# A change to a kernel

A Trainium2 kernel in raw Bass. Each change is traced through the code before it is run; then its result is given, and at the end why.

## The inputs

From the reference program:

~~~python
kernel_name = 'mk_seq_postln_d1_jaxref_r4_9f0d09'
~~~

The reference program's inputs, by name, type and shape:

~~~text
L0_attn_query: float32 [16, 512, 256]
L0_attn_wq: float32 [256, 256]
L0_attn_wk: float32 [256, 256]
L0_attn_wv: float32 [256, 256]
L0_attn_wo: float32 [256, 256]
L0_attn_Aq: float32 [256, 8]
L0_attn_Bq: float32 [8, 256]
L0_attn_Av: float32 [256, 8]
L0_attn_Bv: float32 [8, 256]
L0_ffn_W_exp: float32 [256, 1024]
L0_ffn_b_exp: float32 [1024]
L0_ffn_up_weights: float32 [10, 512, 2, 2]
L0_ffn_up_bias: float32 [1024]
L0_ffn_down_weights: float32 [10, 512, 2, 2]
L0_ffn_W_con: float32 [1024, 256]
L0_ffn_b_con: float32 [256]
L0_ffn_down_bias: float32 [256]
~~~

## The kernel

This version passes the check below. Parts that the changes do not touch are left out, as marked.

~~~python
import concourse.bass as bass
from concourse import mybir
from contextlib import ExitStack
FP32 = mybir.dt.float32
BF16 = mybir.dt.bfloat16
F32R = mybir.dt.float32r
ALU = mybir.AluOpType
ACT = mybir.ActivationFunctionType
AX = mybir.AxisListType
B, T, D = 16, 512, 256
H, DH = 16, 16
HID = 1024
P = 128
NT = T // P
KD = D // P
NHT = HID // P
GH = 4
NG = H // GH
UG = 5
NU = NG * UG
LEAD = 8
R = 8
HP = H // 2
GP = GH // 2
ROWS = P // 2
NK = 3 * DH
NM = 2
EPS = 1e-5
LORA = 4.0
SCALE = 0.25
STAGES_IN = 7
STAGES_X = 3
NPAIR = HID // 2
DMA = 16
SETUP_UNITS = (
# ... lines 36 to 40 left out
SCALED = {"XU": "XUA", "XD": "XDA"}
def finish():
    y, z = B - 2, B - 1
    def all_of(kind, b, *ns):
        return [(kind, b, n) for n in ns]
    def second(b, n):
        return [("W2B", b, n), ("W2E", b, n)]
    return (
        all_of("GE", y, 0) + all_of("PV", z, 3) + all_of("OE", z, 3) + all_of("RAW", z, 3) +
        all_of("W1", y, 5, 6) + all_of("HI", y, 0) + all_of("W1", y, 7) + all_of("LO", y, 0, 1) +
        all_of("GE", y, 1) + all_of("SMOC", z, 1) + all_of("ON", z, 0) +
        all_of("BIAS", y, 0, 1) + all_of("XRES", z, 0, 1) + all_of("W2", y, 0, 1, 2) + all_of("HI", y, 1) +
        all_of("RCP", z, 1) + all_of("REC", z, 1) + all_of("RB", z, 1) + all_of("LO", y, 2, 3) +
        second(y, 0) + second(y, 1) + all_of("ON", z, 1) +
        all_of("WO", z, 0) + all_of("LNS", z, 0) + all_of("WO", z, 1) + all_of("LNS", z, 1) +
        second(y, 2) + all_of("LNA", z, 0) + all_of("W2", y, 3) + second(y, 3) +
        all_of("LNB", z, 0, 1) + all_of("XT", z, 0, 1) + all_of("LNS", y, 2, 3) + all_of("LNA", y, 1) +
        all_of("W1", z, 0, 1) + all_of("LNB", y, 2, 3) + [("OUT", y, 0)] + all_of("W1", z, 2, 3) +
        all_of("GE", z, 0) + all_of("BIAS", z, 0, 1) + all_of("W1", z, 4) + all_of("HI", z, 0) +
        all_of("LO", z, 0, 1) + all_of("W1", z, 5, 6, 7) + all_of("GE", z, 1) + all_of("W2", z, 0, 1, 2) +
        all_of("HI", z, 1) + all_of("LO", z, 2, 3) + second(z, 0) + second(z, 1) + all_of("LNS", z, 2) +
        second(z, 2) + all_of("W2", z, 3) + second(z, 3) + all_of("LNS", z, 3) + all_of("LNA", z, 1) +
        all_of("LNB", z, 2, 3) + [("OUT", z, 0)])
def steps(i, static):
    if static and i >= B:
        return finish() if i == B else []
    out = []
    def put(kind, b, n=0, top=B):
        if not static or 0 <= b < top:
            out.append((kind, b, n))
    def gemm(kind, b, n):
        put(kind, b, n)
        if kind == "W2":
            put("W2B", b, n)
            put("W2E", b, n)
        if kind in ("MT", "PV"):
            put({"MT": "MOUT", "PV": "OE"}[kind], b, n)
    def early(p):
        if p == 0:
            put("FILL", i, 3)
            if static and i == -1:
                gemm("QK", 0, 0)
            gemm("QK", i + 1, 1)
            for n in range(5, 8):
                gemm("W1", i - 2, n)
        elif p == 1:
            put("PV", i - 1, 3)
            gemm("MT", i, 1)
            put("OE", i - 1, 3)
            gemm("QK", i + 1, 2)
            put("HIGH", i + 1, 0)
            put("LOW", i + 1, 0)
            put("RAW", i - 1, 3)
            put("MROW", i, 1)
            put("SMOC", i - 1, 1)
            put("QKH", i + 1, 0)
            put("BIAS", i - 2, 0)
        elif p == 2:
            gemm("QK", i + 1, 3)
            put("RCP", i - 1, 1)
            put("QKL", i + 1, 0)
            put("REC", i - 1, 1)
            if not static or i >= 0:
                gemm("V", i + 1, 0)
            put("HI", i - 2, 1)
        elif p == 3:
            put("HIGH", i + 1, 1)
            put("LOW", i + 1, 1)
            if static and i == -1:
                put("WV", 0)
                gemm("V", 0, 0)
            gemm("V", i + 1, 1)
            put("LO", i - 2, 2)
            put("LO", i - 2, 3)
            put("QKH", i + 1, 1)
            gemm("W2", i - 2, 0)
            gemm("W2", i - 2, 1)
            put("BIAS", i - 2, 1)
            put("XRES", i - 1, 1)
        elif p == 4:
            put("QKL", i + 1, 1)
            gemm("PV", i, 0)
            gemm("MT", i, 2)
            put("ON", i - 1, 1)
            put("MROW", i, 2)
            put("FILL", i + 1, 0)
            if static and i == -1:
                put("FILL", 0, 1)
            put("RAW", i, 0)
        elif p == 5:
            gemm("WO", i - 1, 0)
            put("LNS", i - 1, 0)
            gemm("WO", i - 1, 1)
        elif p == 6:
            put("W2", i - 2, 2)
            put("W2B", i - 2, 2)
            gemm("MT", i, 3)
            put("W2E", i - 2, 2)
            gemm("W2", i - 2, 3)
            put("LNA", i - 1, 0)
            put("MROW", i, 3)
        elif p == 7:
            gemm("PV", i, 1)
            if not static or i >= 0:
                put("FILL", i + 1, 1)
            put("RAW", i, 1)
            gemm("XT", i - 1, 0)
            gemm("XT", i - 1, 1)
        elif p == 8:
            put("SMOC", i, 0)
            for n in range(4):
                gemm("W1", i - 1, n)
        else:
            gemm("W1", i - 1, 4)
            gemm("QK", i + 2, 0)
            if not static or i >= 0:
                gemm("MT", i + 1, 0)
            put("MROW", i + 1, 0)
            if static and i == -1:
                put("FILL", 0, 2)
            gemm("PV", i, 2)
            put("RCP", i, 0)
            put("REC", i, 0)
            put("RB", i, 0)
    def between(p):
        if p == 6:
            put("LNB", i - 1, 0)
            put("LNB", i - 1, 1)
        elif p == 8 and static and i == -1:
            gemm("MT", 0, 0)
    def late(p):
        if p == 0:
            put("ROPE", i + 1, 0)
            put("GE", i - 2, 1)
        elif p == 1:
            put("XRES", i - 1, 0)
            put("VC", i)
        elif p == 2:
            put("ROPE", i + 1, 1)
            put("RB", i - 1, 1)
        elif p == 4:
            put("LNS", i - 2, 2)
            put("XTL", i + 2, 0, B + 1)
        elif p == 5:
            put("LNS", i - 1, 1)
        elif p == 6:
            put("XHI", i + 2, 0, B + 1)
        elif p == 7:
            put("LNS", i - 2, 3)
            if not static or i >= 0:
                put("FILL", i + 1, 2)
        elif p == 8:
            if not static or i < B - 1:
                put("GE", i - 1, 0)
        elif p == 9:
            put("RAW", i, 2)
            put("LNB", i - 2, 2)
            put("LNB", i - 2, 3)
            put("OUT", i - 2)
            if not static or i < B - 1:
                put("HI", i - 1, 0)
    def last(p):
        if p == 0:
            put("LO", i - 2, 1)
        elif p == 2:
            put("ON", i - 1, 0)
        elif p == 7:
            put("XLO", i + 2, 0, B + 1)
        elif p == 8:
            put("LNA", i - 2, 1)
        elif p == 9:
            if not static or i < B - 1:
                put("LO", i - 1, 0)
    for p in range(NU // 2):
        early(p)
        for when, at, kind, first, count in SETUP_UNITS:
            if static and (i, p) == (when, at) and kind in SCALED:
                for k in range(first, first + count):
                    out.append((SCALED[kind], 0, k))
# ... lines 220 to 230 left out
        for when, at, kind, first, count in SETUP_UNITS:
            if static and (i, p) == (when, at):
                for k in range(first, first + count):
                    out.append((kind, 0, k))
    return out
ST_BANK = [m % 4 for m in range(2 * NU)]
ST_BEFORE = [max(k - 2 * NU * (k >= m) for k in range(2 * NU) if ST_BANK[k] == ST_BANK[m])
             for m in range(2 * NU)]
PER = {"PV": NG, "QK": 4, "V": 2, "MT": NG, "WO": 2, "XT": KD, "W1": NHT, "W2": NT, "UM": NHT, "UT": 4, "DM": NHT}
RING = 4
def tiles(order):
    return [(kind, b, n, r) for kind, b, n in order if kind in PER or kind == "S" for r in range(1 + (kind == "S"))]
SHARED = [(kind, b - 5, n, r) for kind, b, n, r in tiles(steps(5, True))]
TURN = [(kind, n) for kind, _, n, _ in SHARED].index(("W1", 1)) + 1
BANK = {(kind, n, r): (k + (-len(SHARED) % RING) * (k >= TURN)) % RING for k, (kind, _, n, r) in enumerate(SHARED)}
EARLY = sum((tiles(steps(i, True)) for i in (-1, 0, 1, 2)), [])
FIRST = {tile: (k - len(EARLY)) % RING for k, tile in enumerate(EARLY)}
HELD = {"W2B": "W2", "W2E": "W2", "OE": "PV"}
def bank(kind, b, n, r=0):
    kind = HELD.get(kind, kind)
    if isinstance(b, int) and (kind, b, n, r) in FIRST:
        return FIRST[kind, b, n, r]
    return BANK[kind, n, r]
def layer(nc, xT_d, x_d, wqk_d, wv_d, lora_d, wo_d, wexpT_d, upin_d, dnin_d, wx_d, bx_d, wcon_d,
          bout_d, cs_d, ident_d, mask_d, out_d):
    ctx = ExitStack()
    with ctx:
        def sb(name, shape, dt=FP32):
            return ctx.enter_context(nc.sbuf_tensor(name, shape, dt))
        def pb(name, shape, dt=FP32):
            return ctx.enter_context(nc.psum_tensor(name, shape, dt))
        def sem(name):
            return ctx.enter_context(nc.semaphore(name))
# ... lines 264 to 271 left out
        rot_hi = sb("rot_hi", [P, 2, T], F32R)
        v_new = sb("v_new", [P, NT, D])
        v_aug = sb("v_aug", [P, NT, H, 2 * DH])
        o_raw = sb("o_raw", [P, T])
# ... lines 276 to 281 left out
        with ExitStack() as before_g_hi0:
            setup = before_g_hi0.enter_context(nc.sbuf_tensor("setup", [P, P + 32], FP32))
        g_hi0 = sb("g_hi0", [P, NHT // 2, T], F32R)
        with ExitStack() as before_g_lo:
            gact = before_g_lo.enter_context(nc.sbuf_tensor("gact", [P, NHT, T], FP32))
# ... lines 287 to 310 left out
        with ExitStack() as before_w2:
            win_dn = before_w2.enter_context(nc.sbuf_tensor("win_dn", [P, 2, HID], FP32))
        w2_hi = sb("w2_hi", [P, NHT, D], F32R)
        with ExitStack() as before_w2_lo:
            con = before_w2_lo.enter_context(nc.sbuf_tensor("con", [P, NHT, D], FP32))
        w2_lo = sb("w2_lo", [P, NHT, D], F32R)
        x1T_hi, x1T_lo = x1T[:, 0, :, :], x1T[:, 1, :, :]
        g_hi = [g_hi0[:, :, :], x1T[:, :, :, :].rearrange("p a k t -> p (a k) t")]
        tmp_x = win_dn[:, 0, :].rearrange("p (n x c) -> p n x c", n=2, x=2)
        ga = gact[:, :, :].rearrange("p a c -> p (a c)")
        mat = [[ga[:, (2 * k + j) * HID:(2 * k + j + 1) * HID] for j in range(2)]
               for k in range(2)]
        mat = [[two[m % 2] for m in range(STAGES_IN)] for two in mat]
        mat[1][-1] = win_dn[:, 1, :]
        wqk = pT[:, 0, :].rearrange("p (k c) -> p k c", k=KD)
        wv = pT[:, 1, 0:KD * D].rearrange("p (k c) -> p k c", k=KD)
        lora = pT[0:R, 2, :].rearrange("p (a c) -> p a c", a=4)
        mask = pT[:, 3, 0:2 * P]
        b_out = pT[:, 3, T:2 * T].rearrange("p (a c) -> p a c", a=2)
        o_flat = o_c[:, :, :].rearrange("p a c -> p (a c)")
        y_flat = y[:, :, :].rearrange("p a c -> p (a c)")
        win = [[o_flat, y_flat], [win_dn[:, 0, :], win_dn[:, 1, :]]]
        half_up = (y, x_res)
        tile_up = [half_up[t // 4][:, t % 4, :] for t in range(NHT)]
        tile_dn = [con[:, t, :] for t in range(NHT)]
        xT = r_b
        ps_t = pb("ps_t", [P, 4, T])
        ps_m = pb("ps_m", [P, RING, T])
        ps_lora = [ps_t[:, n, 0:D] for n in range(4)]
        qk_scr = nc.dram_tensor("qk_scr", (B, 2, 3, DH, H, T), FP32, kind="Internal").ap()
        o_scr = nc.dram_tensor("o_scr", (B, NG, P, T), FP32, kind="Internal").ap()
        m_scr = nc.dram_tensor("m_scr", (B, NG, NM, GH * NT, P), FP32, kind="Internal").ap()
        r_scr = nc.dram_tensor("r_scr", (B, 2, 8, T), FP32, kind="Internal").ap()
        xT_in = sem("xT_in")
        xres_in = [sem(f"xres{n}_in") for n in range(2)]
        st_done, exp_done, mask_done = sem("st_done"), sem("exp_done"), sem("mask_done")
        s_done, max_done, mhi_done = sem("s_done"), sem("max_done"), sem("m_hi_done")
        raw_out = sem("raw_out")
        sm_in, rcp_done, rec_out = sem("sm_in"), sem("rcp_done"), sem("rec_out")
        oc_in = [sem(f"oc{n}_in") for n in range(2)]
        rb_in, on_done = [sem(f"rb{n}_in") for n in range(2)], sem("on_done")
        xh_done, xl_done, x1h_done = sem("xT_hi_done"), sem("xT_lo_done"), sem("x1T_hi_done")
        mrow_out, mrow_in = sem("mrow_out"), sem("mrow_in")
        done = {k: sem(f"{k}_done") for k in PER}
        evac = {k: sem(f"{k}_evac") for k in PER}
        evac_w1 = [sem("W1_evac_act"), sem("W1_evac_dve")]
        rope_done, high_done, low_done = sem("rope_done"), sem("rot_hi_done"), sem("rot_lo_done")
        qkh_out, qkl_out, ones = sem("qk_hi_out"), sem("qk_lo_out"), sem("ones")
        fill = [sem(f"fill{g}") for g in range(NG)]
        vcopy = sem("vcopy")
        st6 = [sem("ln1_stats"), sem("ln2_stats")]
        mv2 = [sem("ln1_mv"), sem("ln2_mv")]
        ve1 = [sem("ln1_ve"), sem("ln2_ve")]
        pw1 = [sem("ln1_pow"), sem("ln2_pow")]
        lnd = [sem("ln1_done"), sem("ln2_done")]
        ghi_done, glo_done = sem("g_hi_done"), [sem(f"g_lo{half}_done") for half in range(2)]
        w2h_done = sem("w2_hi_done")
        x1b_done, gelu_done, out_sent = sem("x1b_done"), sem("gelu_done"), sem("out_sent")
        c_in, wx_in, c_ready = sem("c_in"), sem("wx_in"), sem("c_ready")
        w_in = [sem("wqk_in"), sem("wv_in")]
        lo_in, cs_in, wz_in = sem("lora_in"), sem("cos_in"), sem("w_con_in")
        we_in = [sem(f"w_exp{k}_in") for k in range(2)]
        lora_mm, lora_add = sem("lora_mm"), sem("lora_add")
        win_in = [[sem(f"{w}_w{half}_in") for half in range(2)] for w in ("up", "down")]
        bf = [sem("up_stage"), sem("down_stage")]
        bx = [sem("up_cross"), sem("down_cross")]
        bt = [sem("up_products"), sem("down_products")]
        bb = sem("bias_stage")
        w_hi, w_lo = sem("w_hi"), sem("w_lo")
        w1h_done = sem("w1_hi_done")
        pool_c = sem("pool_c")
        passed = {nc.sync: sem("sp_passed"), nc.vector: sem("dve_passed"), nc.gpsimd: sem("pool_passed")}
        FILLN = 4 * DMA
        N_WX = 2
        block = ctx.enter_context(nc.Block())
        def each(eng, one):
            for i in (-1, 0, 1, 2):
                for s in steps(i, True):
                    one(s)
            with eng.Fori(3, B - 1) as i:
                for s in steps(i, False):
                    one(s)
            for i in (B - 1, B, B + 1):
                for s in steps(i, True):
                    one(s)
        def rotates_on(b):
            return nc.vector if isinstance(b, int) and b == 0 else nc.gpsimd
        def rotate(eng, b, n):
            eng.wait_ge(evac["QK"], 4 * b + 2 * n + 2)
            eng.tensor_tensor(rot[:, n, 0, :], rot[:, n, 0, :], rope_in[:, 0, :], ALU.subtract)
            eng.tensor_tensor(rot[:, n, 1, :], rot[:, n, 1, :], rope_in[:, 1, :], ALU.add)\
                .then_inc(rope_done, 1)
        def high_of(b, n):
            return x1T_hi if isinstance(b, int) and (b, n) == (0, 1) else rot_hi[:, :, :]
        def lows_on(b, j):
            return nc.vector if j > 1 or (isinstance(b, int) and b >= B - 2) else nc.gpsimd
        def low_parts(eng, b, j):
            half, part = j // 2, slice(2 * (j % 2), 2 * (j % 2) + 2)
            g = gact[:, 2 * j:2 * j + 2, :]
            eng.wait_ge(ghi_done, 4 * b + j + 1)
            eng.tensor_tensor(g_lo[:, 2 * j:2 * j + 2, :], g, g_hi[half][:, part, :].bitcast(FP32), ALU.subtract)\
               .then_inc(glo_done[half], 1)
        def rot_low(eng, b, n):
            eng.wait_ge(high_done, 2 * b + n + 1)
            eng.tensor_tensor(rot[:, n, :, :], rot[:, n, :, :], high_of(b, n).bitcast(FP32),
                              ALU.subtract).then_inc(low_done, 1)
        def x_low(eng, b):
            eng.wait_ge(xh_done, b + 1)
            eng.tensor_tensor(xT_lo[:, :, :], xT[:, :, :], xT_hi[:, :, :].bitcast(FP32),
                              ALU.subtract).then_inc(xl_done, 1)
        def wait(eng, s, value):
            if isinstance(value, int) and value <= 0:
                return
            eng.wait_ge(s, value)
        def hold(eng, s, value):
            if isinstance(value, int):
                wait(eng, s, value)
            else:
                eng.wait_ge(s, value)
                eng.sem_inc(passed[eng], 1)
        @block.sync
        def _(sp):
# ... lines 433 to 442 left out
            def one(step):
# ... lines 444 to 487 left out
                elif kind == "MOUT":
                    hold(sp, evac["MT"], NG * b + n + 1)
                    sp.dma_start(m_scr[b, n, :, :, :].rearrange("a k q -> k a q"), m_row).then_inc(mrow_out, DMA)
                elif kind == "MROW":
# ... lines 492 to 496 left out
                elif kind == "RAW":
                    hold(sp, evac["PV"], NG * b + n + 1)
                    sp.dma_start(o_scr[b, n, :, :], o_raw[:, :]).then_inc(raw_out, DMA)
                elif kind == "SMOC":
# ... lines 501 to 506 left out
                    sp.dma_start(o_c[:, n, :], both[:, 0:DH, :]).then_inc(oc_in[n], DMA)
                elif kind == "REC":
                    hold(sp, rcp_done, 2 * b + n + 1)
                    sp.dma_start(r_scr[b, n, :, :].rearrange("h (c t) -> (h c) t", c=8), r_m[:, :])\
                      .then_inc(rec_out, DMA)
                elif kind == "RB":
                    hold(sp, rec_out, DMA * (2 * b + n + 1))
                    hold(sp, on_done, 2 * b)
                    if n == 0:
                        hold(sp, xl_done, min(b + 3, B + 1) if isinstance(b, int) else b + 3)
                    sp.dma_start(r_b[:, n, :],
                                 r_scr[b, n, :, :].unsqueeze(1).broadcast_to([8, DH, T]))\
                      .then_inc(rb_in[n], DMA)
                elif kind == "OUT":
                    hold(sp, lnd[1], 2 * (b + 1))
                    sp.dma_start(out_d[b, :, :].rearrange("(a p) c -> p a c", p=P), y[:, :, :])\
                      .then_inc(out_sent, DMA)
            each(sp, one)
            sp.wait_ge(out_sent, DMA * B)
        @block.tensor
        def _(pe):
            pe.wait_ge(lo_in, DMA)
            for n in range(2 * KD):
                w, k = n // KD, n % KD
                pe.matmul(ps_lora[n], lora[:, w, k * P:(k + 1) * P], lora[:, 2 + w, :],
                          start=True, stop=True).then_inc(lora_mm, 1)
            pe.wait_ge(lora_add, KD)
            def mm3(out, w, x, low=None, w_low=None):
                n = len(w[0])
                for j, (a, c) in enumerate(((0, 0), (1, 0), (0, 1))):
                    if a and w_low:
                        pe.wait_ge(*w_low)
                    if c and low:
                        pe.wait_ge(*low)
                    for k in range(n):
                        mm = pe.matmul(out, w[a][k], x[c][k], start=(j == 0 and k == 0),
                                       stop=(j == 2 and k == n - 1))
                return mm
            last = [None] * RING
            def evacuated(kind, b, n, r):
                if kind == "S":
                    wait(pe, max_done, 2 * (NU * b + n) + r + 1)
                elif kind == "W1":
                    wait(pe, evac_w1[n % 2], NHT // 2 * b + n // 2 + 1)
                else:
                    wait(pe, evac[kind], PER[kind] * b + n + 1)
            def one(step):
                kind, b, n = step
                pm = ps_m[:, bank(kind, b, n), :] if kind in PER or kind in HELD else None
                for r in range(2 if kind == "S" else int(kind in PER)):
                    k = bank(kind, b, n, r)
                    if last[k]:
                        evacuated(*last[k])
                    last[k] = (kind, b, n, r)
                if kind == "QK":
                    pe.wait_ge(xh_done, b + 1)
                    start = isinstance(b, int) and (b, n) == (0, 0)
                    if start:
                        pe.wait_ge(w_hi, 1)
                    mm = mm3(pm,
                             [[w[:, k, n * P:(n + 1) * P] for k in range(KD)] for w in (wqk_hi, wqk_lo)],
                             [[x[:, k, :] for k in range(KD)] for x in (xT_hi, xT_lo)],
                             (xl_done, b + 1) if n == 0 else None, (w_lo, 1) if start else None)
                    mm.then_inc(done["QK"], 1)
                elif kind == "V":
                    if isinstance(b, int) and b == 0:
                        pe.wait_ge(lora_add, 2 * KD)
                        pe.wait_ge(w_lo, 2)
                    for j in range(2):
                        ts = slice((2 * n + j) * P, (2 * n + j + 1) * P)
                        mm = mm3(pm[:, j * D:(j + 1) * D],
                                 [[x[:, k, ts] for k in range(KD)] for x in (xT_hi, xT_lo)],
                                 [[w[:, k, :] for k in range(KD)] for w in (wv_hi, wv_lo)])
                    mm.then_inc(done["V"], 1)
                elif kind == "S":
                    g, u = n // UG, n % UG
                    if isinstance(b, int) and (b, n) == (0, 0):
                        pe.wait_ge(c_ready, 3)
                    if u == 0:
                        pe.wait_ge(fill[g], FILLN * (b + 1))
                    scores = [ps_m[:, bank(kind, b, n, r), :] for r in range(2)]
                    def s_mm(r, off, x, qt, start):
                        rows, pr = slice(ROWS * r, ROWS * r + NK), GP * g + x
                        return pe.matmul(scores[r][:, off:off + (qt + 1) * P],
                                         q_st[rows, pr, qt * P:(qt + 1) * P],
                                         k_st[rows, pr, 0:(qt + 1) * P], start=start, stop=False,
                                         skip_group_check=True)
# ... lines 594 to 620 left out
                elif kind == "ST":
                    g, u = n // UG, n % UG
                    if u == 0:
                        pe.wait_ge(mrow_in, 2 * DMA * (NG * b + g + 1))
                    wait(pe, exp_done, 2 * NU * b + max(ST_BEFORE[2 * n:2 * n + 2]) + 1)
                    def t_mm(r, off, x, kt, start):
                        rows, pr = slice(ROWS * r, ROWS * r + NK + NM), GP * g + x
                        return pe.matmul(ps_t[:, ST_BANK[2 * n + r], off:off + (NT - kt) * P],
                                         k_st[rows, pr, kt * P:(kt + 1) * P],
                                         q_st[rows, pr, kt * P:T], start=start, stop=True,
                                         skip_group_check=True)
# ... lines 632 to 649 left out
                elif kind == "PV":
                    pe.wait_ge(vcopy, b + 1)
                    pe.wait_ge(mask_done, NU * b + UG * n + UG)
                    for c, (kt, q0, off) in enumerate(((0, 0, 0), (1, P, T + P), (3, 3 * P, T), (2, 2 * P, None))):
                        for j in range(GH):
                            src = pT[:, GH * (n % 2) + j, off:off + T - q0] if off is not None else \
                                pT[:, 2 * GH, T * (j % 2) + 2 * P * (j // 2):T * (j % 2) + 2 * P * (j // 2 + 1)]
                            mm = pe.matmul(pm[32 * j:32 * j + 32, q0:T],
# ... lines 658 to 674 left out
                elif kind == "W1":
                    if n == 0:
                        pe.wait_ge(x1h_done, 2 * b + 2)
                    mm = mm3(pm,
                             [[w[:, k, n * P:(n + 1) * P] for k in range(KD)] for w in (w1_hi, w1_lo)],
                             [[x[:, k, :] for k in range(KD)] for x in (x1T_hi, x1T_lo)],
                             (evac["XT"], 2 * b + 2) if n == 0 else None)
                    mm.then_inc(done["W1"], 1)
                elif kind in ("W2", "W2B"):
                    half = int(kind == "W2B")
                    cols, ks = slice(n * P, (n + 1) * P), range(NHT // 2)
                    if n == 0:
# ... lines 687 to 697 left out
                    if half:
                        mm.then_inc(done["W2"], 1)
                elif kind == "UM":
                    if n == 0:
# ... lines 702 to 722 left out
                              start=True, stop=True).then_inc(done["DM"], 1)
            for i in (-1, 0, 1, 2):
                for s in steps(i, True):
                    one(s)
            with pe.Fori(3, B - 1) as i:
                for kind, b, n, r in SHARED[-2 * RING:]:
                    last[BANK[kind, n, r]] = (kind, b + i - 1, n, r)
                for s in steps(i, False):
                    one(s)
            for kind, b, n, r in SHARED[-2 * RING:]:
                last[BANK[kind, n, r]] = (kind, b + B - 2, n, r)
            for i in (B - 1, B, B + 1):
                for s in steps(i, True):
                    one(s)
        @block.scalar
        def _(act):
            act.dma_start(wqk, wqk_d.rearrange("(k p) c -> p k c", p=P)).then_inc(w_in[0], DMA)
            act.dma_start(wv, wv_d.rearrange("(k p) c -> p k c", p=P)).then_inc(w_in[1], DMA)
            act.wait_ge(lora_add, KD)
            act.activation(wqk_hi[:, :, :], wqk, ACT.Copy).then_inc(w_hi, 1)
            act.wait_ge(xT_in, DMA)
            act.activation(xT_hi[:, :, :], xT[:, :, :], ACT.Copy).then_inc(xh_done, 1)
            for half, cols in enumerate((slice(0, HID - NHT * 2), slice(HID - NHT * 2, 2 * HID - NHT * 2))):
                act.dma_start(win[0][half][:, 0:cols.stop - cols.start], upin_d[:, cols])\
                   .then_inc(win_in[0][half], DMA)
            def one(step):
                kind, b, n = step
                pm = ps_m[:, bank(kind, b, n), :] if kind in PER or kind in HELD else None
                if kind == "ST":
                    g, u = n // UG, n % UG
                    if u in (0, GH):
                        wait(act, done["PV"], NG * b + g - int(u == 0))
                    for r in range(2):
                        slot, half = (2 * GH, r) if u == GH else (GH * (g % 2) + 2 * (u // 2) + r, u % 2)
                        act.wait_ge(st_done, 2 * (NU * b + n) + r + 1)
                        act.activation(pT[:, slot, half * T:(half + 1) * T],
                                       ps_t[:, ST_BANK[2 * n + r], :],
                                       ACT.Exp, scale=SCALE).then_inc(exp_done, 1)
                elif kind == "OE" and n < NG - 1:
                    act.wait_ge(done["PV"], NG * b + n + 1)
                    wait(act, raw_out, DMA * (NG * b + n))
                    act.activation(o_raw[:, :], pm, ACT.Copy).then_inc(evac["PV"], 1)
                elif kind == "V":
                    act.wait_ge(done["V"], 2 * b + n + 1)
                    wait(act, vcopy, b)
                    act.activation(v_new[:, 2 * n:2 * n + 2, :].rearrange("p a c -> p (a c)"),
                                   pm, ACT.Copy).then_inc(evac["V"], 1)
                elif kind == "WV":
                    act.wait_ge(lora_add, 2 * KD)
                    act.activation(wv_hi[:, :, :], wv, ACT.Copy).then_inc(w_hi, 1)
                elif kind == "VC":
                    wait(act, done["PV"], NG * b)
                    act.wait_ge(evac["V"], 2 * b + 2)
                    act.wait_ge(pool_c, 1)
                    act.activation(v_aug[:, :, :, 0:DH],
                                   v_new[:, :, :].rearrange("p a (h d) -> p a h d", h=H), ACT.Copy)\
                       .then_inc(vcopy, 1)
                elif kind == "HIGH":
                    act.wait_ge(rope_done, 2 * b + n + 1)
                    if not (isinstance(b, int) and b == 0):
                        act.wait_ge(qkh_out, 2 * DMA * (2 * b + n))
                        act.wait_ge(low_done, 2 * b + n)
                    act.activation(high_of(b, n), rot[:, n, :, :], ACT.Copy).then_inc(high_done, 1)
                elif kind == "XT":
                    act.wait_ge(done["XT"], 2 * b + n + 1)
                    wait(act, done["W2"], NT * b)
                    act.activation(x1T_hi[:, n, :], pm, ACT.Copy).then_inc(x1h_done, 1)
                elif kind == "UT":
                    k, half = n // 2, n % 2
                    act.wait_ge(done["UT"], n + 1)
                    act.activation(w1_hi[:, k, T * half:T * (half + 1)], pm, ACT.Copy)\
                       .then_inc(w1h_done, 1)
                elif kind == "UM":
                    act.wait_ge(done["UM"], n + 1)
                    act.activation(b_x[:, 0, n:n + 1], pm[:, D:D + 1], ACT.Copy).then_inc(bb, 1)
                    act.activation(tile_up[n], pm[:, 0:D], ACT.Copy).then_inc(evac["UM"], 1)
                elif kind == "DM":
                    act.wait_ge(done["DM"], n + 1)
                    act.activation(w2_hi[:, n, :], pm[:, 0:D], ACT.Copy).then_inc(w2h_done, 1)
                elif kind in ("XUA", "XDA"):
                    k = int(kind == "XDA")
                    if not n and not k:
                        act.wait_ge(evac["UM"], NHT)
                    first, second, st, p = pair((tile_up, tile_dn)[k], k, n)
                    if n > 1:
                        act.wait_ge(bx[k], 2 * (n - 1))
                    elif k:
                        act.wait_ge(wz_in, DMA)
                        act.wait_ge(bx[0], 2 * (11 + n))
                    elif not n:
                        act.wait_ge(bf[1], STAGES_IN - 1)
                    for x, tile in enumerate((second, first)):
                        act.activation(tmp_x[:, n % 2, x, :], tile, ACT.Copy,
                                       scale=w_x[:, k, st, 1 + x, p:p + 1]).then_inc(bt[k], 1)
                elif kind == "XHI":
                    act.wait_ge(xT_in, DMA * (b + 1))
                    act.wait_ge(done["QK"], 4 * b)
                    act.wait_ge(done["V"], 2 * b)
                    act.activation(xT_hi[:, :, :], xT[:, :, :], ACT.Copy).then_inc(xh_done, 1)
                elif kind == "W1" and n % 2 == 0:
                    act.wait_ge(done["W1"], NHT * b + n + 1)
# ... lines 824 to 830 left out
                elif kind == "HI":
                    act.wait_ge(gelu_done, 2 * b + n + 1)
                    if isinstance(b, int) and (b, n) == (0, 0):
                        act.wait_ge(bx[1], 12 * 2)
                    wait(act, done["W2"], NT * b)
                    for j in range(2):
                        k = NHT // 2 * n + 2 * j
                        act.activation(g_hi[n][:, 2 * j:2 * j + 2, :], gact[:, k:k + 2, :], ACT.Copy)\
                           .then_inc(ghi_done, 1)
            each(act, one)
        @block.vector
        def _(dve):
            def lora_in(n):
                dve.wait_ge(w_in[n // KD], DMA)
                dst = (wqk, wv)[n // KD][:, n % KD, 0:D]
                dve.wait_ge(lora_mm, n + 1)
                dve.scalar_tensor_tensor(out=dst, in0=ps_lora[n], scalar=LORA, in1=dst,
                                         op0=ALU.mult, op1=ALU.add).then_inc(lora_add, 1)
# ... lines 849 to 856 left out
            def one(step):
                kind, b, n = step
                pm = ps_m[:, bank(kind, b, n), :] if kind in PER or kind in HELD else None
                if kind == "S":
                    g, u = n // UG, n % UG
                    if u == 0:
                        wait(dve, done["MT"], NG * b + g - 1)
                    for r in range(2):
                        scores = ps_m[:, bank(kind, b, n, r), :]
# ... lines 866 to 876 left out
                elif kind == "QK":
                    dve.wait_ge(done["QK"], 4 * b + n + 1)
                    odd = n % 2
                    if odd:
                        wait(dve, rope_done, 2 * b + n // 2)
                        products = rope_in[:, :, :]
                    else:
                        if n == 0:
                            wait(dve, qkl_out, 2 * DMA * b)
                        products = rot[:, n // 2, :, :]
                    dve.tensor_tensor(products[:, 0, :], pm, cs[:, odd, :], ALU.mult)
                    dve.tensor_tensor(products[:, 1, :], pm, cs[:, 1 - odd, :], ALU.mult)\
                       .then_inc(evac["QK"], 1)
                elif kind == "ROPE" and rotates_on(b) == nc.vector:
                    rotate(dve, b, n)
                elif kind == "LOW" and rotates_on(b) == nc.vector:
                    rot_low(dve, b, n)
                elif kind == "WV":
                    for k in range(KD, 2 * KD):
                        lora_in(k)
                    dve.wait_ge(w_hi, 2)
                    dve.tensor_tensor(wv_lo[:, :, :], wv, wv_hi[:, :, :].bitcast(FP32), ALU.subtract)\
                       .then_inc(w_lo, 1)
                    dve.wait_ge(c_in, DMA * 4)
                    dve.tensor_tensor(bias_out[:, :], b_out[:, 1, :], b_out[:, 0, :], ALU.add)\
                       .then_inc(c_ready, 1)
                    for r in range(2):
                        rows = slice(ROWS * r, ROWS * (r + 1))
                        ins = dve.tensor_copy(eye[rows, :], ident[rows, rows])
                    ins.then_inc(c_ready, 1)
                    dve.tensor_copy(maskb[:, :, :], mask.rearrange("p (h q) -> p h q", h=2)).then_inc(c_ready, 1)
                elif kind == "MT":
                    dve.wait_ge(done["MT"], NG * b + n + 1)
                    wait(dve, mrow_out, DMA * (NG * b + n))
                    turned = pm[0:GH * NT, 0:P]
                    dve.tensor_copy(m_row[:, 0, :].bitcast(F32R), turned).then_inc(mhi_done, 1)
                    dve.wait_ge(mhi_done, NG * b + n + 1)
                    dve.tensor_tensor(m_row[:, 1, :], turned, m_row[:, 0, :], ALU.subtract)\
                       .then_inc(evac["MT"], 1)
                elif kind == "XT":
                    dve.wait_ge(x1h_done, 2 * b + n + 1)
                    dve.tensor_tensor(x1T_lo[:, n, :], pm, x1T_hi[:, n, :].bitcast(FP32),
                                      ALU.subtract).then_inc(evac["XT"], 1)
                elif kind == "OE" and n == NG - 1:
                    dve.wait_ge(done["PV"], NG * b + n + 1)
                    wait(dve, raw_out, DMA * (NG * b + n))
                    dve.tensor_copy(o_raw[:, :], pm).then_inc(evac["PV"], 1)
                elif kind == "RCP":
                    dve.wait_ge(sm_in, DMA * (2 * b + n + 1))
                    wait(dve, rec_out, DMA * (2 * b + n))
                    dve.reciprocal(r_m[:, :], s_m[:, :]).then_inc(rcp_done, 1)
                elif kind == "WO":
                    dve.wait_ge(done["WO"], 2 * b + n + 1)
                    dve.wait_ge(xres_in[n], DMA * (b + 1))
                    rows = x_res[:, 2 * n:2 * n + 2, :].rearrange("p a c -> p (a c)")
                    dve.tensor_tensor(rows, pm, rows, ALU.add).then_inc(evac["WO"], 1)
                elif kind == "W1" and n % 2:
                    dve.wait_ge(done["W1"], NHT * b + n + 1)
                    dve.tensor_scalar(gact[:, n, :], pm, gbias[:, n:n + 1], None, ALU.add)\
                       .then_inc(evac_w1[1], 1)
                elif kind == "W2E":
                    dve.wait_ge(done["W2"], NT * b + n + 1)
                    dve.wait_ge(x1b_done, 2 * b + n // 2 + 1)
                    dve.tensor_tensor(y[:, n, :], pm[:, 0:D], y[:, n, :], ALU.add)\
                       .then_inc(evac["W2"], 1)
                elif kind == "LNS":
                    ln, half = n // 2, n % 2
                    src, k = ((x_res, "WO"), (y, "W2"))[ln]
                    dve.wait_ge(evac[k], PER[k] * b + PER[k] // 2 * (half + 1))
                    for t in (2 * half, 2 * half + 1):
                        ins = dve.bn_stats(stats[:, ln, t, :], src[:, t, :])
                    ins.then_inc(st6[ln], 1)
                elif kind == "LNA":
                    hold(dve, st6[n], 2 * b + 2)
                    for t in range(NT):
                        ins = dve.bn_aggr(mv[:, n, t, :], stats[:, n, t, :])
                    ins.then_inc(mv2[n], 1)
                    dve.wait_ge(mv2[n], b + 1)
                    dve.tensor_scalar(ve[:, n, :], mv[:, n, :, 1], EPS, None, ALU.add)\
                       .then_inc(ve1[n], 1)
                elif kind == "LNB":
                    ln, half = n // 2, n % 2
                    src = (x_res, y)[ln]
                    dve.wait_ge(pw1[ln], b + 1)
                    for t in (2 * half, 2 * half + 1):
                        ins = dve.tensor_scalar(src[:, t, :], src[:, t, :], mv[:, ln, t, 0:1],
# ... lines 963 to 966 left out
                elif kind == "UT":
# ... lines 968 to 970 left out
                    dve.tensor_tensor(w1_lo[:, k, cols], pm, w1_hi[:, k, cols].bitcast(FP32),
                                      ALU.subtract).then_inc(evac["UT"], 1)
                elif kind == "DM":
                    dve.wait_ge(w2h_done, n + 1)
                    dve.tensor_tensor(w2_lo[:, n, :], pm[:, 0:D], w2_hi[:, n, :].bitcast(FP32),
                                      ALU.subtract).then_inc(evac["DM"], 1)
                elif kind == "LO" and lows_on(b, n) == nc.vector:
                    low_parts(dve, b, n)
# ... lines 979 to 1010 left out
        def _(pool):
# ... lines 1012 to 1017 left out
            def one(step):
# ... lines 1019 to 1039 left out
                elif kind == "ROPE" and rotates_on(b) == nc.gpsimd:
                    rotate(pool, b, n)
                elif kind == "ON":
                    pool.wait_ge(rb_in[n], DMA * (b + 1))
                    pool.wait_ge(oc_in[n], DMA * (b + 1))
# ... lines 1045 to 1050 left out
                elif kind == "BIAS":
                    pool.wait_ge(done["XT"], KD * (b + 1))
                    pool.wait_ge(c_ready, 3)
                    wait(pool, out_sent, DMA * b)
                    half = slice(2 * n, 2 * n + 2)
                    pool.tensor_tensor(y[:, half, :], x_res[:, half, :],
# ... lines 1057 to 1063 left out
    def table(st):
        if st == STAGES_IN - 1:
            return w[1][:, 0:2 * NHT * 2 ** st]
        return w[0][:, NHT * (2 ** (st + 1) - 2):NHT * (2 ** (st + 2) - 2)]
# ... lines 1068 to 1084 left out
def pair(tiles, k, n):
    st, p = (n // 4, STAGES_X - 1 - n // 4)[k], n % 4
    size = 2 ** st
    a = (p // size) * 2 * size + p % size
    return tiles[a], tiles[a + size], st, p
def kernel(**inputs):
# ... lines 1091 to 1093 left out
    def inp(name):
        return np.asarray(inputs["L0_" + name])
# ... lines 1096 to 1102 left out
    def stage_weights(w, turned):
        w = w.reshape(w.shape[0], NPAIR, 4).transpose(0, 2, 1)
        return w[:, [0, 2, 1, 3]] if turned else w
    up, down = stage_weights(inp("ffn_up_weights"), False), stage_weights(inp("ffn_down_weights"), True)
    def path_tables(raw, turned):
        out = []
        for st in (range(STAGES_IN) if not turned else reversed(range(STAGES_IN))):
            low, high = 2 ** st, 2 ** (STAGES_IN - 1 - st)
            w = raw[st].reshape(NHT, high, low, 2, 2)
            if turned:
                w = np.broadcast_to(w.transpose(3, 2, 0, 1, 4), (high, 2, low, NHT, high, 2))
            else:
                w = np.broadcast_to(w.transpose(1, 4, 0, 3, 2)[:, :, None], (high, 2, low, NHT, 2, low))
            out.append(w.reshape(P, -1))
        return np.concatenate(out, axis=1)
    def across(w):
        return w[STAGES_IN:].reshape(STAGES_X, 4, 4, P).transpose(3, 0, 1, 2)
# ... lines 1120 to 1144 left out
    for name in arrays:
        arrays[name] = np.ascontiguousarray(arrays[name])
        a = arrays[name]
        args.append(nc.dram_tensor(f"in_{name}", a.shape, mybir.dt.from_np(a.dtype), kind="ExternalInput").ap())
    args.append(nc.dram_tensor("out_0", (B, T, D), FP32, kind="ExternalOutput").ap())
# ... lines 1150 to 1153 left out
~~~

## The check

Each version is built for the chip and then run in the instruction-level simulator with its race detector on. The run must end, and the outputs must be finite and agree with the reference within bounds. A version can fail by a data race, a semaphore race, a deadlock, NaN or inf, wrong values, a read of memory that it has not written, or a refusal by the build. The simulator fills memory that was never written with NaN and refuses most reads of bytes that still belong to an earlier tile. The race detector takes semaphore waits and drains, with what follows from them, as order. Queue order serves between TensorE's matmuls and transposes, except in the row-tile case below; on another engine it does not order a compute instruction's write after an earlier compute instruction's read, whatever the distance. It also counts as data races, when nothing orders them, two engines on one PSUM bank and 32-partition quadrant, reads included; two matmuls from different row tiles of one tiling mode into one bank and quadrant; and two Pool instructions in which different Q7 cores both read or both write the same 16 partitions, the cores being counted from each operand's start partition. A wait on an engine's compute instruction covers its earlier compute instructions. Most reads of SBUF or PSUM bytes last written under another tensor's name are refused, padding included.

## Change 1, to the kernel above

~~~diff
--- before.py
+++ after.py
@@ -100,8 +100,6 @@
             put("RCP", i - 1, 1)
             put("QKL", i + 1, 0)
             put("REC", i - 1, 1)
-            if not static or i >= 0:
-                gemm("V", i + 1, 0)
             put("HI", i - 2, 1)
         elif p == 3:
             put("HIGH", i + 1, 1)
@@ -113,15 +111,19 @@
             put("LO", i - 2, 2)
             put("LO", i - 2, 3)
             put("QKH", i + 1, 1)
-            gemm("W2", i - 2, 0)
-            gemm("W2", i - 2, 1)
+            put("W2", i - 2, 0)
+            put("W2", i - 2, 1)
+            put("W2B", i - 2, 0)
+            put("W2B", i - 2, 1)
+            put("W2E", i - 2, 0)
+            put("W2E", i - 2, 1)
             put("BIAS", i - 2, 1)
+            put("ON", i - 1, 1)
             put("XRES", i - 1, 1)
         elif p == 4:
             put("QKL", i + 1, 1)
             gemm("PV", i, 0)
             gemm("MT", i, 2)
-            put("ON", i - 1, 1)
             put("MROW", i, 2)
             put("FILL", i + 1, 0)
             if static and i == -1:
@@ -163,7 +165,9 @@
             put("REC", i, 0)
             put("RB", i, 0)
     def between(p):
-        if p == 6:
+        if p == 2 and (not static or i >= 0):
+            gemm("V", i + 1, 0)
+        elif p == 6:
             put("LNB", i - 1, 0)
             put("LNB", i - 1, 1)
         elif p == 8 and static and i == -1:
@@ -353,6 +357,7 @@
         mrow_out, mrow_in = sem("mrow_out"), sem("mrow_in")
         done = {k: sem(f"{k}_done") for k in PER}
         evac = {k: sem(f"{k}_evac") for k in PER}
+        evac_v = [sem("V_evac_dve"), sem("V_evac_act")]
         evac_w1 = [sem("W1_evac_act"), sem("W1_evac_dve")]
         rope_done, high_done, low_done = sem("rope_done"), sem("rot_hi_done"), sem("rot_lo_done")
         qkh_out, qkl_out, ones = sem("qk_hi_out"), sem("qk_lo_out"), sem("ones")
@@ -546,6 +551,8 @@
             def evacuated(kind, b, n, r):
                 if kind == "S":
                     wait(pe, max_done, 2 * (NU * b + n) + r + 1)
+                elif kind == "V":
+                    wait(pe, evac_v[n], b + 1)
                 elif kind == "W1":
                     wait(pe, evac_w1[n % 2], NHT // 2 * b + n // 2 + 1)
                 else:
@@ -762,17 +769,18 @@
                     act.wait_ge(done["PV"], NG * b + n + 1)
                     wait(act, raw_out, DMA * (NG * b + n))
                     act.activation(o_raw[:, :], pm, ACT.Copy).then_inc(evac["PV"], 1)
-                elif kind == "V":
+                elif kind == "V" and n:
                     act.wait_ge(done["V"], 2 * b + n + 1)
                     wait(act, vcopy, b)
                     act.activation(v_new[:, 2 * n:2 * n + 2, :].rearrange("p a c -> p (a c)"),
-                                   pm, ACT.Copy).then_inc(evac["V"], 1)
+                                   pm, ACT.Copy).then_inc(evac_v[1], 1)
                 elif kind == "WV":
                     act.wait_ge(lora_add, 2 * KD)
                     act.activation(wv_hi[:, :, :], wv, ACT.Copy).then_inc(w_hi, 1)
                 elif kind == "VC":
                     wait(act, done["PV"], NG * b)
-                    act.wait_ge(evac["V"], 2 * b + 2)
+                    for s in evac_v:
+                        act.wait_ge(s, b + 1)
                     act.wait_ge(pool_c, 1)
                     act.activation(v_aug[:, :, :, 0:DH],
                                    v_new[:, :, :].rearrange("p a (h d) -> p a h d", h=H), ACT.Copy)\
@@ -917,6 +925,10 @@
                     dve.wait_ge(x1h_done, 2 * b + n + 1)
                     dve.tensor_tensor(x1T_lo[:, n, :], pm, x1T_hi[:, n, :].bitcast(FP32),
                                       ALU.subtract).then_inc(evac["XT"], 1)
+                elif kind == "V" and not n:
+                    dve.wait_ge(done["V"], 2 * b + 1)
+                    wait(dve, vcopy, b)
+                    dve.tensor_copy(v_new[:, 0:2, :].rearrange("p a c -> p (a c)"), pm).then_inc(evac_v[0], 1)
                 elif kind == "OE" and n == NG - 1:
                     dve.wait_ge(done["PV"], NG * b + n + 1)
                     wait(dve, raw_out, DMA * (NG * b + n))
~~~

### Trace

1. The diff, hunk by hunk.
   - H1 drops `gemm("V", i + 1, 0)` from early(2).
   - H2, in early(3), turns W2 0, W2B 0, W2E 0, W2 1, W2B 1, W2E 1 into W2 0, W2 1, W2B 0, W2B 1, W2E 0, W2E 1. It also moves `ON(i-1,1)` from early(4) to before `XRES`.
   - H3 puts V(i+1,0) in between(2).
   - H4 adds the semaphores `evac_v[0..1]`.
   - H5 makes PE's `evacuated` wait on `evac_v[n]` for V.
   - H6 leaves ACT only V n=1, incrementing `evac_v[1]`, and makes VC wait on both semaphores.
   - H7 has DVE copy V n=0 from its `ps_m` bank into `v_new[:, 0:2, :]`.

2. Which V steps exist? At i=-1 the guard in between(2) is false, and the later arms need p==6 or p==8. V(0,0) still comes from early(3), after `put("WV", 0)`. At i=0 between(2) gives V(1,0), at i=3..14 it gives V(i+1,0), and at i=15 `put` drops b=16. Each of the 16 batches has n=0 once, then n=1 from early(3).

3. Are the ring banks still consistent? SHARED holds 40 S tiles plus PV 4, QK 4, V 2, MT 4, WO 2, XT 2, W1 8 and W2 4, which is 70. The pad is -70 mod 4 = 2, as before. V moves only inside p=2, ahead of W1 1 in p=8, so `TURN` is unchanged. Only V 0 and tiles it crosses in p=2 get new banks. The lines that interleave S, ST and `between` are left out, but `BANK` and `FIRST` are computed from the same `steps` output that PE, DVE and ACT follow.

4. Does the entry to Fori agree? The last 8 EARLY tiles get (-8+j) mod 4 = j mod 4. The last 8 SHARED tiles get (62+j+2) mod 4 = j mod 4. They agree, so `last` names the true holders. An S unit takes two consecutive indices, and the only jump is right after W1 1, so its row tiles stay in different banks. PE and DVE both index through `bank(...,r)`.

5. Can a bank be reused before its reader is done? PE waits for the former holder through `evacuated`. For V(b,0) this is now `wait(pe, evac_v[0], b + 1)`. DVE increments it once per batch, so the values are 1, 2, ..., 16. For V(b,1) it is `evac_v[1]` at b+1, incremented once per batch by ACT. Old pairs counted 2b+n+1 on one semaphore; each new one counts b+1 on its own. Each has a single incrementing engine, so no other increment can meet the wait.

6. Does DVE read a finished V? It waits for `done["V"]` >= 2b+1. PE increments it once per V step, n=0 before n=1: V(0,0) makes 1, V(0,1) makes 2, V(7,0) makes 15, V(15,0) makes 31. The wait is exact. The semaphore is on the last `mm` for j=1, and MATMULs complete in program order, so both 256-column halves are written. Source and destination are each 512 fp32 per partition. VectorE may read PSUM, and the output is SBUF.

7. Is `v_new` protected? VC reads all four rows on ACT after `for s in evac_v: act.wait_ge(s, b + 1)`, covering DVE rows 0-1 and ACT rows 2-3. For the next write, DVE does `wait(dve, vcopy, b)`, so V(1,0) needs vcopy 1 and V(8,0) needs 8. VC(b-1) had then finished reading. At b=0 the helper skips the wait and no VC has run. ACT keeps the same wait for n=1.

8. Could the DVE wait on `vcopy` close a cycle? V(i+1,0) at p=2 needs VC(i), placed in late(1). VC(i) needs `done["PV"]` NG*i, whose last step PV(i-1,3) is in early(1). It also needs `evac_v` at i+1, from V(i,0) and V(i,1) of iteration i-1. Everything lies earlier in the common order. DVE's own OE(i-1,3) is in early(1) too, so nothing DVE owes VC stands behind its new V.

9. First trip, i=-1. DVE's WV step makes `w_lo` reach 2 and `lora_add` 4, which PE's V(0,0) requires, and then reaches `V` for b=0. PE waits for neither `c_ready` nor `evac_v` there beyond the former holder of the bank. DVE's `c_in` wait stands in WV before as well as after the change. The step finishes.

10. Does moving V's matmuls expose `xT_hi` or `xT_lo`? XHI(i+2), in late(6), waits for `done["V"]` >= 2(i+2), meaning both V(i+1) tiles. XLO(i+2) waits for `xh_done` i+3, so it follows too. The low parts were made before QK(i+1,0), which waited on `xl_done` b+1. RB and XTL overwrite `xT`, which V does not read.

11. W2 0 and W2 1 are open together: does one clear the other's bits? They are adjacent tiles, neither is W1 1, so they hold different banks. `first_mm` clears only its own bank. W2B is not in PER, claims nothing and leaves `last` alone; `HELD` gives it W2's bank. No other tile is claimed between W2 0 and W2B 1. `done["W2"]` is incremented in the order 0, 1, and W2E n waits for NT*b+n+1: for b=1, 5 and 6.

12. The W2 operand waits are partly left out; the printed frame tests `n == 0`. W2 0 still precedes W2 1, and W2B 0 precedes W2B 1 and follows W2 0, so waits made at n=0 still stand first. finish() already runs W2 0, 1, 2 before their second halves. LO(i-2,2..3), which makes the second-half low parts, is ahead of all of them. W2E's `x1b_done` at 2b+1 comes from BIAS(i-2,0) in early(1). No cycle appears.

13. ON(i-1,1) now comes earlier on Pool. It needs `rb_in[1]` and `oc_in[1]` at DMA*(b+1). SMOC(i-1,1) is in early(1), REC in early(2) and RB(i-1,1) in late(2), all before early(3). RB waits for `on_done` 2(i-1), from the previous batch's ON steps. ON(i-1,0), in last(2), still precedes, so the `on_done` order is kept. The rest of ON is left out; its own waits move with it. The neighbours BIAS and XRES concern `y` and `x_res`, while the printed ON waits concern `r_b` and `o_c`.

14. Was something relying on the old ACT increment for an order? PE no longer learns of ACT progress directly through V 0. ST checks `exp_done`, PV checks `vcopy` and `mask_done`, W1 0 checks `x1h_done`, and bank claims check each holder. DVE's W1 writes to `gact` follow `done["W1"]`, whose PE chain has waited for XT on ACT, behind HI. Those links are untouched. A remaining use of `evac["V"]` would hang, as nothing increments it now, but the printed uses are all replaced.

15. Forecast: no fault is found. The riskiest new access is DVE's write of `v_new[:, 0:2, :]` against VC's read on ACT. It is closed by `wait(dve, vcopy, b)` one way and by the loop over `evac_v` the other. The bank read is closed by `done["V"]` and `evac_v[0]`. What is left is the unseen parts of ON and W2. A pass is expected.

Verdict before the run: it passes the check (chance of passing: 90 in 100).

### Result

The version passed the check. It also gave the right result on a Trainium2 chip.

## Why change 1 passed

A near version failed with a semaphore race:

~~~text
SemaphoreRace: PE (I-937) waits for semaphore $136 V_evac >= 1, which can be met by DVE (I-5420) (incremented it to 1) and also by Activation (I-4303) (incremented it to 2): on hardware the wait may pass after either.
~~~

From that version to this one:

~~~diff
--- before.py
+++ after.py
@@ -358,4 +358,5 @@
         done = {k: sem(f"{k}_done") for k in PER}
         evac = {k: sem(f"{k}_evac") for k in PER}
+        evac_v = [sem("V_evac_dve"), sem("V_evac_act")]
         evac_w1 = [sem("W1_evac_act"), sem("W1_evac_dve")]
         rope_done, high_done, low_done = sem("rope_done"), sem("rot_hi_done"), sem("rot_lo_done")
@@ -551,4 +552,6 @@
                 if kind == "S":
                     wait(pe, max_done, 2 * (NU * b + n) + r + 1)
+                elif kind == "V":
+                    wait(pe, evac_v[n], b + 1)
                 elif kind == "W1":
                     wait(pe, evac_w1[n % 2], NHT // 2 * b + n // 2 + 1)
@@ -771,5 +774,5 @@
                     wait(act, vcopy, b)
                     act.activation(v_new[:, 2 * n:2 * n + 2, :].rearrange("p a c -> p (a c)"),
-                                   pm, ACT.Copy).then_inc(evac["V"], 1)
+                                   pm, ACT.Copy).then_inc(evac_v[1], 1)
                 elif kind == "WV":
                     act.wait_ge(lora_add, 2 * KD)
@@ -777,5 +780,6 @@
                 elif kind == "VC":
                     wait(act, done["PV"], NG * b)
-                    act.wait_ge(evac["V"], 2 * b + 2)
+                    for s in evac_v:
+                        act.wait_ge(s, b + 1)
                     act.wait_ge(pool_c, 1)
                     act.activation(v_aug[:, :, :, 0:DH],
@@ -925,5 +929,5 @@
                     dve.wait_ge(done["V"], 2 * b + 1)
                     wait(dve, vcopy, b)
-                    dve.tensor_copy(v_new[:, 0:2, :].rearrange("p a c -> p (a c)"), pm).then_inc(evac["V"], 1)
+                    dve.tensor_copy(v_new[:, 0:2, :].rearrange("p a c -> p (a c)"), pm).then_inc(evac_v[0], 1)
                 elif kind == "OE" and n == NG - 1:
                     dve.wait_ge(done["PV"], NG * b + n + 1)
~~~

The riskiest place is the split of V's evacuation between two engines. DVE now copies n=0 and ACT copies n=1, and for b=0, the case reported, nothing orders ACT's copy after DVE's: ACT's V step waits only for `done["V"]` >= 2b+2 and `vcopy` >= b.

The near version let both engines increment `evac["V"]`. PE claimed V 0's old bank with a wait for 2b+n+1, which is 1 for b=0, n=0. The message says that either increment can meet that `V_evac >= 1`. It saw DVE reach 1 and Activation reach 2, but the other order was possible. Where PE claims the bank behind such a wait alone, as W2 0 does in the loop, it could then write the bank while DVE still read it; that overlap was not run.

Here `wait(pe, evac_v[n], b + 1)` names one semaphore per half, and each has one incrementing engine. VC waits for both at b+1 before it reads `v_new`. In the other direction, `wait(dve, vcopy, b)` keeps DVE off rows that VC(b-1) still reads, and ACT has the same wait.

The deciding rule follows from the message: an increment that a wait did not count, but that could meet it in place of one that it counted, must be ordered after the wait or after the increments that the wait counted. In the kernel before the change ACT made both V increments, in its own queue order, so `V_evac >= 1` could only mean V 0. This version passed the check and gave the right result on a Trainium2 chip.

The trace in hindsight. The forecast was right. Step 5 decided it: it gave each V semaphore a single incrementing engine and matched PE's b+1 wait to one increment per batch. Steps 6 and 7 closed the bank read and the reuse of `v_new`. The recounts agree: 70 shared tiles with pad 2, `done["V"]` 2b+1 for n=0, W2E waits 5 and 6 for b=1.

Steps 3, 12 and 13 rested partly on left-out lines: the S interleave, the W2 waits and the body of ON. The pass settles these doubts for the check.

To carry over. When the evacuation of alternate tiles is split between two engines, look at every wait on the old shared count: a wait for the first increment no longer names its producer unless each engine has its own semaphore or the other engine's increment is ordered after the first increment or after the wait.
